# A change to a kernel

A Trainium2 kernel in raw Bass. Each change is traced through the code before it is run; then its result is given, and at the end why.

## The inputs

From the reference program:

~~~python
kernel_name = 'mk_xattn_seq_d1_seqx_r4_0bd340'
~~~

The reference program's inputs, by name, type and shape:

~~~text
x: float32 [8, 112, 256]
ctx_1024: float32 [8, 375, 256]
L0_xattn_W_qkv: float32 [768, 256]
L0_xattn_b_qkv: float32 [768]
L0_xattn_W_o: float32 [256, 256]
L0_xattn_b_o: float32 [256]
L0_xattn_ln_gamma: float32 [256]
L0_xattn_ln_beta: float32 [256]
~~~

## The kernel

This version passes the check below. Parts that the changes do not touch are left out, as marked.

~~~python
from contextlib import ExitStack
import numpy as np
import concourse.bass as bass
from concourse import mybir
F32 = mybir.dt.float32
F32R = mybir.dt.float32r
ACT = mybir.ActivationFunctionType
ALU = mybir.AluOpType
AX_X = mybir.AxisListType.X
B, Q, KV, D, H, DK = 8, 112, 375, 256, 16, 16
EPS = 1e-5
PART = 128
EC = D // PART
NC = 3
KC = KV // NC
KVP = KV + 1
NP = H // 2
NG = H // 4
UNITS = NG * NC
GB = 3
VW = DK + 1
SIDES = 2 * DK
KROW = NP * KVP
Q_STACKS = ((0, 1), (1, 3), (3, 6), (6, B))
NQ = len(Q_STACKS)
# ... lines 26 to 71 stand in the diff
    _i, _u = divmod(_n, UNITS)
    MAX_HEADS.append(range(_h, min(B * H, _h + (FIRST_HEADS[_i] if _i < len(FIRST_HEADS) else HEADS)[_u])))
assert MAX_HEADS[-1].stop == B * H
def build(nc, x_nat, xT, ctxT, wT, woT, b_cols, bv_cols, b_o, gamma, beta, out):
    ctx = ExitStack()
    with ctx:
        def sb(name, shape, dt=F32):
            return ctx.enter_context(nc.sbuf_tensor(name, shape, dt))
        def sem(name):
            return ctx.enter_context(nc.semaphore(name))
# ... lines 82 to 95 left out
        q_hl = sb("q_hl", [PART, 2, 2, GB, Q], F32R)
        q_stack = [sb(f"q_stack{k}", [PART, 2, NP, b1 - b0, Q], F32R) for k, (b0, b1) in enumerate(Q_STACKS)]
        x_hl = (q_stack[3][:, :, :, :, :].rearrange("p s a b q -> p (s a b q)")[:, 0:2 * EC * B * Q]
                .rearrange("p (s e n) -> p s e n", s=2, e=EC))
        v_sb = [sb(f"v_sb{i}", [PART, NC, H, VW]) for i in range(VR)]
        ident = sb("ident", [PART, PART])
        bqk = sb("bqk", [PART, 4])
        bv = sb("bv", [PART, EC])
        bo_rows = sb("bo_rows", [Q, D])
# ... lines 105 to 116 stand in the diff
        z = [sb(f"z{i}", [Q, D]) for i in range(2)]
        stats = sb("stats", [Q, 6])
        mv = [sb(f"mv{i}", [Q, 2]) for i in range(2)]
        var_eps = sb("var_eps", [Q, 1])
        minus_half = sb("minus_half", [Q, 1])
        rstd = sb("rstd", [Q, 1])
        yo = [sb(f"yo{i}", [Q, D]) for i in range(2)]
# ... lines 124 to 129 left out
        bqk_in, bv_in, const_in, xb_in = sem("bqk_in"), sem("bv_in"), sem("const_in"), sem("xb_in")
        w_in = [sem(f"w_in{k}") for k in range(3)]
        x_in = [sem(f"x_in{g}") for g in range(NQ)]
        c_in = [sem(f"c_in{i}") for i in range(2)]
        q_in = [[sem(f"q_in{k}_{side}") for side in range(2)] for k in range(NQ)]
        k_in = [[sem(f"k_in{i}_{t}") for t in range(2)] for i in range(3)]
        shift_in = [sem(f"shift_in{i}") for i in range(2)]
        half_in = [sem(f"half_in{t}") for t in range(2)]
        stored = [sem(f"stored{i}") for i in range(2)]
        w_hi, w_lo, wv_lo, x_hi, x_lo = sem("w_hi"), sem("w_lo"), sem("wv_lo"), sem("x_hi"), sem("x_lo")
        c_hi, c_lo, c_pad = sem("c_hi"), sem("c_lo"), sem("c_pad")
        ident_clear, ident_ready = sem("ident_clear"), sem("ident_ready")
        pv_clear = sem("pv_clear")
        k_ones = [sem(f"k_ones{i}") for i in range(3)]
        q_clear = [sem(f"q_clear{k}") for k in range(NQ)]
        v_ones, bv_ready = sem("v_ones"), sem("bv_ready")
        m_full = [sem(f"m_full{i}") for i in range(len(JOBS))]
        q_hi, q_lo, k_hi, k_lo = sem("q_hi"), sem("q_lo"), sem("k_hi"), sem("k_lo")
# ... lines 148 to 154 stand in the diff
        bias_ready, xb_ready = sem("bias_ready"), sem("xb_ready")
        z_ready, stats_ready, mv_ready = sem("z_ready"), sem("stats_ready"), sem("mv_ready")
        half_ready, var_ready = sem("half_ready"), sem("var_ready")
        half_taken, half_norm, half_normT = sem("half_taken"), sem("half_norm"), sem("half_normT")
        last_scaled, last_ready = sem("last_scaled"), sem("last_ready")
        rstd_ready, y_ready, y_scaled, yo_ready = sem("rstd_ready"), sem("y_ready"), sem("y_scaled"), sem("yo_ready")
        W_ORDER = (1, 0, 2)
        WIDE = UNITS * (B - 2) + HALF
# ... lines 163 to 168 left out
        def q_stack_of(b):
            return [b0 <= b < b1 for b0, b1 in Q_STACKS].index(True)
        def m_job(*job):
            m = [job in jobs for jobs in JOBS].index(True)
            return m, JOBS[m].index(job)
# ... lines 174 to 180 stand in the diff
            "OT": lambda b: (o_norm_ready, b + 1),
            "ONT": lambda b: (o_normT_ready, b + 1),
            "OUT": lambda b: (z_ready, b + 1),
            "OT_HALF": lambda k: (half_norm, k + 1),
            "ONT_HALF": lambda k: (half_normT, k + 1),
        }
        def wait_full(eng, *job):
            m, n = m_job(*job)
            eng.wait_ge(m_full[m], n + 1)
            return m_bank[m]
# ... lines 191 to 198 left out
        def stack_q(queue, k, side):
            n = Q_STACKS[k][1] - Q_STACKS[k][0]
            queue.wait_ge(q_hi, 2 * k + 2)
            queue.wait_ge(q_lo, 2 * k + 2)
            queue.wait_ge(q_clear[k], 1)
            for slot, part in enumerate((0, 0, 1)):
                first = SPREAD * DK * side + slot
                to = q_stack[k][first:first + SPREAD * (DK - 1) + 1:SPREAD, side, :, :, :]
                at = 64 * side
                queue.dma_start(
                    to.rearrange("d a b q -> d a (b q)").bitcast(F32),
                    q_parts(k)[at:at + 64, part, :, 0:n, :].rearrange("r t b q -> r t (b q)").bitcast(F32)
                ).then_inc(q_in[k][side], 16)
        block = ctx.enter_context(nc.Block())
        @block.sync
        def _(sp):
# ... lines 215 to 217 left out
            def load_x(k):
                sp.dma_start(x_raw[:, :, q_rows(k)], xsrc[:, :, q_rows(k)]).then_inc(x_in[k], 16)
            def load_context(b):
                if b >= 2:
                    sp.wait_ge(c_lo, b - 1)
                sp.dma_start(c_raw[b % 2][:, :, 0:KV], csrc[:, :, b, :]).then_inc(c_in[b % 2], 16)
            def load_w(k):
                sp.dma_start(w_raw[:, :, k * D:(k + 1) * D], wsrc[:, :, k * D:(k + 1) * D]).then_inc(w_in[k], 16)
# ... lines 226 to 229 left out
            load_context(1)
            load_x(1)
            load_x(2)
            load_x(3)
            load_context(2)
            def stack_k(b, t):
# ... lines 236 to 242 stand in the diff
                    last = SPREAD * (SIDES - 1) + slot
                    sp.dma_start(
                        k_stack[b % 3][slot:last + 1:SPREAD, HP * t:HP * (t + 1), :].rearrange("r a n -> r (a n)")
                        .bitcast(F32),
                        k_hl[b % 2][:, part, t, :].bitcast(F32)).then_inc(k_in[b % 3][t], 16)
            def store(b):
                if b < B - 1:
                    sp.wait_ge(yo_ready, b + 1)
                else:
                    sp.wait_ge(last_ready, 1)
                sp.dma_start(out[b], yo[b % 2][:, :]).then_inc(stored[b % 2], 16)
            stack_k(0, 0)
            stack_q(sp, 0, 0)
            stack_k(0, 1)
            load_context(3)
            for t in range(2):
# ... lines 259 to 280 stand in the diff
        @block.gpsimd
        def _(pool):
            nc.gpsimd.memset(q_stack[0][:].bitcast(F32), 0.0).then_inc(q_clear[0], 1)
            nc.gpsimd.memset(k_stack[0][:].bitcast(F32), 1.0).then_inc(k_ones[0], 1)
            nc.gpsimd.memset(k_stack[1][:].bitcast(F32), 1.0).then_inc(k_ones[1], 1)
            at = slice(2 * D, 3 * D)
            pool.wait_ge(w_hi, W_ORDER.index(2) + 1)
            nc.gpsimd.tensor_tensor(w_hl[1][:, :, at], w_raw[:, :, at], w_hl[0][:, :, at].bitcast(F32),
                                    op=ALU.subtract).then_inc(wv_lo, 1)
# ... lines 290 to 295 left out
            nc.gpsimd.memset(q_stack[1][:].bitcast(F32), 0.0).then_inc(q_clear[1], 1)
            def context_lo(b):
                pool.wait_ge(c_hi, b + 1)
                nc.gpsimd.tensor_tensor(c_hl[b % 2][:, 1, :, :], c_raw[b % 2][:, :, :],
                                        c_hl[b % 2][:, 0, :, :].bitcast(F32), op=ALU.subtract).then_inc(c_lo, 1)
            pool.wait_ge(c_lo, 2)
            context_lo(2)
            nc.gpsimd.memset(k_stack[2][:].bitcast(F32), 1.0).then_inc(k_ones[2], 1)
            pool.wait_ge(x_lo, 2)
            for k in range(2, NQ):
                pool.wait_ge(x_hi, k + 1)
# ... lines 307 to 313 stand in the diff
            for tile, source in ((bo_rows, b_o), (g_rows, gamma), (be_rows, beta)):
                pool.dma_start(tile[:], source.partition_broadcast(Q)).then_inc(const_in, 16)
            pool.wait_ge(x_lo, NQ)
            pool.dma_start(xb[:, :, :], x_nat.rearrange("b q d -> q b d")).then_inc(xb_in, 16)
            def clear_q():
                for t in range(2):
                    wait_full(pool, "Q", 3, t)
                for side in range(2):
                    for a in range(NP):
                        last = nc.gpsimd.memset(q_stack[3][:, side, a, :, :].bitcast(F32), 0.0)
                last.then_inc(q_clear[3], 1)
            def subtract_k(b, t):
# ... lines 326 to 335 stand in the diff
            def inverse_deviation(b):
                pool.wait_ge(mv_ready, b + 1)
                if b < B - 1:
# ... lines 339 to 343 left out
            def scale_rows(b):
# ... lines 345 to 347 left out
                nc.gpsimd.tensor_scalar(yo[b % 2][:, :], z[b % 2][:, :], mv[b % 2][:, 0:1], rstd[:, 0:1],
                                        op0=ALU.subtract, op1=ALU.mult).then_inc(y_ready, 1)
                pool.wait_ge(y_ready, b + 1)
                nc.gpsimd.tensor_tensor(yo[b % 2][:, :], yo[b % 2][:, :], g_rows[:, :],
                                        op=ALU.mult).then_inc(y_scaled, 1)
# ... lines 353 to 372 stand in the diff
        @block.scalar
        def _(act):
            wsrc = wT.rearrange("(e p) n -> p e n", p=PART)
            def load_w(k):
                act.dma_start(w_raw[:, :, k * D:(k + 1) * D], wsrc[:, :, k * D:(k + 1) * D]).then_inc(w_in[k], 16)
# ... lines 378 to 382 left out
            def w_hi_part(k):
                act.wait_ge(w_in[k], 16)
                nc.scalar.copy(w_hl[0][:, :, k * D:(k + 1) * D], w_raw[:, :, k * D:(k + 1) * D]).then_inc(w_hi, 1)
            def context_hi(b):
                act.wait_ge(c_in[b % 2], 16 * (b // 2 + 1))
# ... lines 388 to 394 stand in the diff
                if k >= 2:
                    for side in range(2):
                        act.wait_ge(q_in[k - 1][side], 48)
                n = Q_STACKS[k][1] - Q_STACKS[k][0]
                nc.scalar.activation(q_parts(k)[:, 0, t, 0:n, :],
                                     src[:, 0:q_width(k)].rearrange("p (b q) -> p b q", b=n),
                                     ACT.Identity,
                                     bias=bqk[:, t:t + 1]).then_inc(q_hi, 1)
            def k_hi_part(b, t):
                src = wait_full(act, "K", b, t)
                if b >= 2:
                    act.wait_ge(k_in[(b - 2) % 3][t], 48 * ((b - 2) // 3 + 1))
                nc.scalar.activation(k_hl[b % 2][:, 0, t, :], src[:, 0:KVP], ACT.Identity,
                                     bias=bqk[:, 2 + t:3 + t]).then_inc(k_hi, 1)
            def take_k(b, t):
                src = wait_full(act, "K", b, t)
                if b > AHEAD:
                    act.wait_ge(k_lo, 2 * (b - 1) + t + 1)
                nc.scalar.activation(k_full[:, t, :], src[:, 0:KVP], ACT.Identity,
                                     bias=bqk[:, 2 + t:3 + t]).then_inc(k_taken, 1)
                act.wait_ge(k_taken, 2 * (b - AHEAD) + t + 1)
                act.wait_ge(k_in[(b - 2) % 3][t], 48 * ((b - 2) // 3 + 1))
                nc.scalar.copy(k_hl[b % 2][:, 0, t, :], k_full[:, t, :]).then_inc(k_hi, 1)
            def v_part(b, n):
                src = wait_full(act, "V", b, n)
                if b >= VR:
                    act.wait_ge(pv_done, NG * (b - VR + 1))
                else:
                    act.wait_ge(v_ones, b + 1)
                c0, chunks = (0, 2) if n == 0 else (2, 1)
                nc.scalar.copy(v_sb[b % VR][0:KC, c0:c0 + chunks, :, 0:DK],
                               src[0:KC, 0:chunks * D].rearrange("p (c h d) -> p c h d", c=chunks, h=H)
                               ).then_inc(v_ready, 1)
# ... lines 428 to 438 left out
            for n in range(2):
                v_part(0, n)
            x_hi_part(1)
            for t in range(2):
                k_hi_part(1, t)
            context_hi(2)
            for t in range(2):
                q_hi_part(1, t)
            v_part(1, 0)
            for k in range(2, NQ):
# ... lines 449 to 468 stand in the diff
                act.wait_ge(pv_done, NG * (b + 1))
                if b >= 2:
                    m, n = m_job("OT", b - 2)
                    act.wait_ge(m_full[m], n + 1)
                nc.scalar.copy(o_raw[b % 2][:, :], pv_bank[:, 0:NG * Q]).then_inc(o_raw_ready, 1)
            def take_half(k):
                b = B - 1
                act.wait_ge(pv_done, NG * b + NG // 2 * (k + 1))
                if k == 0:
                    wait_full(act, "OT", b - 2)
                at = slice(NG // 2 * Q * k, NG // 2 * Q * (k + 1))
                nc.scalar.copy(o_raw[b % 2][:, at], pv_of(b, NG // 2 * k)[:, at]).then_inc(half_taken, 1)
            def take_half_t(k):
                src = wait_full(act, "ONT_HALF", k)
                nc.scalar.copy(o_normT[(B - 1) % 2][:, k, :], src[:, 0:Q]).then_inc(half_normT, 1)
            def take_o_norm_t(b, *job):
                src = wait_full(act, *job)
                if job[0] == "MT":
                    act.wait_ge(shift_ready, job[1] + 2)
                nc.scalar.copy(o_normT[b % 2][:, :, :],
                               src[:, 0:EC * Q].rearrange("p (k q) -> p k q", k=EC)).then_inc(o_normT_ready, 1)
            for i in range(B):
                for u in range(UNITS):
                    n = UNITS * i + u
                    act.wait_ge(st_full, n + 1)
                    if n >= PR:
                        act.wait_ge(pv_done, (n - PR) // NC + 1)
                    nc.scalar.activation(
                        p_tile[0:KC, n % PR, :, :],
                        st_of(n)[0:KC, 0:4 * Q].rearrange("p (j q) -> p j q", j=4),
# ... lines 499 to 529 stand in the diff
            take_half_t(1)
        @block.vector
        def _(dve):
# ... lines 533 to 536 left out
            def x_lo_part(k):
                dve.wait_ge(x_hi, k + 1)
                at = q_rows(k)
                nc.vector.tensor_tensor(x_hl[:, 1, :, at], x_raw[:, :, at], x_hl[:, 0, :, at].bitcast(F32),
                                        op=ALU.subtract).then_inc(x_lo, 1)
            def w_lo_part(k):
                dve.wait_ge(w_hi, W_ORDER.index(k) + 1)
                at = slice(k * D, (k + 1) * D)
                nc.vector.tensor_tensor(w_hl[1][:, :, at], w_raw[:, :, at], w_hl[0][:, :, at].bitcast(F32),
                                        op=ALU.subtract).then_inc(w_lo, 1)
            def context_lo(b):
                dve.wait_ge(c_hi, b + 1)
                nc.vector.tensor_tensor(c_hl[b % 2][:, 1, :, :], c_raw[b % 2][:, :, :],
                                        c_hl[b % 2][:, 0, :, :].bitcast(F32), op=ALU.subtract).then_inc(c_lo, 1)
            def q_lo_part(k, t):
                m, _ = m_job("Q", k, t)
                dve.wait_ge(q_hi, 2 * k + t + 1)
                n = Q_STACKS[k][1] - Q_STACKS[k][0]
                nc.vector.scalar_tensor_tensor(
                    out=q_parts(k)[:, 1, t, 0:n, :],
                    in0=m_bank[m][:, 0:q_width(k)].rearrange("p (b q) -> p b q", b=n),
                    scalar=bqk[:, t:t + 1], in1=q_parts(k)[:, 0, t, 0:n, :].bitcast(F32),
                    op0=ALU.add, op1=ALU.subtract).then_inc(q_lo, 1)
            def k_lo_part(b, t):
                m, _ = m_job("K", b, t)
                dve.wait_ge(k_hi, 2 * b + t + 1)
                nc.vector.scalar_tensor_tensor(
                    out=k_hl[b % 2][:, 1, t, :], in0=m_bank[m][:, 0:KVP], scalar=bqk[:, 2 + t:3 + t],
                    in1=k_hl[b % 2][:, 0, t, :].bitcast(F32), op0=ALU.add, op1=ALU.subtract).then_inc(k_lo, 1)
            def bias_rows():
                src = wait_full(dve, "BIAS")
                dve.wait_ge(const_in, 48)
                nc.vector.tensor_tensor(bo_rows[:, :], src[0:Q, 0:D], bo_rows[:, :], op=ALU.add).then_inc(bias_ready, 1)
# ... lines 570 to 576 left out
            for t in range(2):
                q_lo_part(0, t)
            context_lo(1)
# ... lines 580 to 582 left out
            for t in range(2):
                k_lo_part(1, t)
            def head_max(n):
                b, h = n // H, n % H
# ... lines 587 to 614 stand in the diff
                dve.wait_ge(rden_ready, b + 1)
                nc.vector.tensor_tensor(o_norm[b % 2][:, :, :], src[:, :, 0:DK],
                                        rden[:, :, :].to_broadcast([Q, H, DK]), op=ALU.mult
                                        ).then_inc(o_norm_ready, 1)
            def layer_norm(b):
                src = wait_full(dve, "OUT", b)
                dve.wait_ge(xb_ready, b + 1)
                if b >= 2:
                    dve.wait_ge(y_ready, b - 1)
                nc.vector.tensor_tensor(z[b % 2][:, :], src[0:Q, D:2 * D], xb[:, b, :], op=ALU.add).then_inc(z_ready, 1)
                dve.wait_ge(z_ready, b + 1)
                nc.vector.bn_stats(stats[:, :], z[b % 2][:, :]).then_inc(stats_ready, 1)
                dve.wait_ge(stats_ready, b + 1)
                nc.vector.bn_aggr(mv[b % 2][:, :], stats[:, :]).then_inc(mv_ready, 1)
# ... lines 629 to 631 left out
                    last = nc.vector.tensor_copy(bv_rows[:, e, :], bv[:, e:e + 1].to_broadcast([PART, Q]))
                last.then_inc(bv_ready, 1)
            for n in range(EARLY_HEADS):
# ... lines 635 to 685 stand in the diff
                nc.vector.reciprocal(rden[:, at, :], src[:, :, DK:VW]).then_inc(rden_ready, 1)
                dve.wait_ge(rden_ready, B + k)
                nc.vector.tensor_tensor(o_norm[(B - 1) % 2][:, at, :], src[:, :, 0:DK],
                                        rden[:, at, :].to_broadcast([Q, H // 2, DK]), op=ALU.mult
                                        ).then_inc(half_norm, 1)
            normalise_half(0)
            layer_norm(B - 2)
            normalise_half(1)
            b = B - 1
            last = wait_full(dve, "OUT", b)[0:Q, D:2 * D]
# ... lines 696 to 704 left out
            nc.vector.scalar_tensor_tensor(out=yo[b % 2][:, :], in0=last, scalar=mv[b % 2][:, 0:1],
                                           in1=g_rows[:, :], op0=ALU.subtract, op1=ALU.mult).then_inc(last_scaled, 1)
# ... lines 707 to 711 left out
        def _(pe):
# ... lines 713 to 729 left out
            def q_project(k, t):
                dst, full = claim("Q", k, t)
                project(dst[:, 0:q_width(k)], lambda a, e: w_hl[a][:, e, t * PART:(t + 1) * PART],
                        lambda a, e: x_hl[:, a, e, q_rows(k)],
                        ((x_hi, k + 1), (w_hi, w_split(0))), (x_lo, k + 1), (w_lo, w_split(0))).then_inc(full, 1)
            def k_project(b, t):
                dst, full = claim("K", b, t)
# ... lines 737 to 749 left out
            def scores_for_max(n):
                b, h = n // H, n % H
                if h % (H // 2) == 0:
                    pe.wait_ge(k_in[b % 3][h // (H // 2)], 48 * (b // 3 + 1))
                k = q_stack_of(b)
                if h < 2 and b == Q_STACKS[k][0]:
                    pe.wait_ge(q_in[k][h], 48)
                if n >= MR:
                    pe.wait_ge(max_read, n - MR + 1)
                side = h % 2
                nc.tensor.matmul(mx_bank[n % MR][0:Q, 0:KVP],
                                 q_stack[k][:, side, q_pair(h // 2), b - Q_STACKS[k][0], :],
# ... lines 762 to 776 stand in the diff
                qk = q_stack_of(i)
# ... lines 778 to 784 stand in the diff
                elif n < WIDE + len(wide_ring):
                    pe.wait_ge(max_read, B * H)
                else:
                    pe.wait_ge(exp_done, n - len(wide_ring) + 1)
                for k in range(2):
                    last = nc.tensor.matmul(st_of(n)[0:KC, k * 2 * Q:(k + 1) * 2 * Q],
                                            k_stack[i % 3][:, 2 * g + k, c * KC:(c + 1) * KC],
                                            q_stack[qk][:, :, q_pair(2 * g + k), i - Q_STACKS[qk][0], :], start=True, stop=True)
                last.then_inc(st_full, 1)
            def values(b, g, chunks=range(NC)):
                pe.wait_ge(exp_done, UNITS * b + NC * g + chunks[-1] + 1)
                if g == 0 and chunks[0] == 0:
                    pe.wait_ge(v_ready, 2 * b + 2)
# ... lines 798 to 809 left out
            def transpose_o(b):
                dst, full = claim("OT", b)
                pe.wait_ge(o_raw_ready, b + 1)
                for g in range(NG):
                    last = nc.tensor.transpose(dst[0:Q, g * PART:(g + 1) * PART],
                                               o_raw[b % 2][:, g * Q:(g + 1) * Q], ident[:, :])
                last.then_inc(full, 1)
# ... lines 817 to 823 left out
            def transpose_o_norm(b):
                dst, full = claim("ONT", b)
                norm_columns(dst, b).then_inc(full, 1)
            def out_project(b):
                dst, full = claim("OUT", b)
                pe.wait_ge(o_normT_ready, b + 1)
                for k in range(EC):
                    last = nc.tensor.matmul(dst[0:Q, D:2 * D], o_normT[b % 2][:, k, :], wo[:, k, :],
                                            start=(k == 0), stop=(k == EC - 1))
                last.then_inc(full, 1)
            def transpose_half(k):
                dst, full = claim("OT_HALF", k)
# ... lines 836 to 841 left out
            def residual():
                dst, _ = claim("OUT", B - 1)
                pe.wait_ge(max_read, B * H)
                pe.wait_ge(xb_ready, B)
                nc.tensor.matmul(dst[0:Q, D:2 * D], ident[0:Q, 0:Q], xb[:, B - 1, :], start=True, stop=False)
            def transpose_norm_half(k):
                dst, full = claim("ONT_HALF", k)
                pe.wait_ge(half_norm, k + 1)
                flat = o_norm[(B - 1) % 2][:, :, :].rearrange("q h d -> q (h d)")
                nc.tensor.transpose(dst[:, 0:Q], flat[:, k * PART:(k + 1) * PART], ident[0:Q, 0:Q]).then_inc(full, 1)
# ... lines 852 to 858 left out
            def bias_of_values():
                pe.wait_ge(bv_ready, 1)
                dst, full = claim("BIAS")
# ... lines 862 to 885 left out
            pe.wait_ge(v_ready, 4)
            pe.wait_ge(pv_clear, 1)
            for i in range(B):
                for u in range(UNITS):
# ... lines 890 to 898 left out
                            values(*divmod(group, NG))
                    if i == 0:
                        for kind, *at in FIRST_JOBS.get(u, ()):
# ... lines 902 to 923 stand in the diff
                        transpose_o_norm(B - 2)
                    if u == UNITS - 1 and i == B - 1:
                        transpose_half(0)
# ... lines 927 to 936 stand in the diff
            transpose_norm_half(0)
            values(B - 1, NG - 1, range(NC - 1))
            values(B - 1, NG - 1, range(NC - 1, NC))
# ... lines 940 to 972 left out
~~~

## The check

Each version is built for the chip and then run in the instruction-level simulator with its race detector on. The run must end, and the outputs must be finite and agree with the reference within bounds. A version can fail by a data race, a semaphore race, a deadlock, NaN or inf, wrong values, a read of memory that it has not written, or a refusal by the build. The simulator fills memory that was never written with NaN and refuses most reads of bytes that still belong to an earlier tile. The race detector takes semaphore waits and drains, with what follows from them, as order. Queue order serves between TensorE's matmuls and transposes, except in the row-tile case below; on another engine it does not order a compute instruction's write after an earlier compute instruction's read, whatever the distance. It also counts as data races, when nothing orders them, two engines on one PSUM bank and 32-partition quadrant, reads included; two matmuls from different row tiles of one tiling mode into one bank and quadrant; and two Pool instructions in which different Q7 cores both read or both write the same 16 partitions, the cores being counted from each operand's start partition. A wait on an engine's compute instruction covers its earlier compute instructions. Most reads of SBUF or PSUM bytes last written under another tensor's name are refused, padding included.

## Change 1, to the kernel above

~~~diff
--- before.py
+++ after.py
@@ -26,46 +26,45 @@
 HP = NP // 2
 SPREAD = PART // SIDES
 PRODUCTS = ((0, 0), (0, 1), (1, 0))
-AHEAD = 3
+AHEAD = 2
 VR = AHEAD + 1
 PR = 3 * NC
 MR = 3
-U_OUT, U_OT, U_BIAS, U_Q = 2, 6, 1, 2
-U_K = (3, 5)
-U_V = ((11, 11, 11), (11, 11, 11), (10, 11, 9))
+U_OUT, U_OT, U_BIAS, U_Q = 2, 6, 1, 1
+U_K = ((4, 6), (3, 5))
+U_V = ((9, 10, 11), (10, 11, 9))
 HALF = UNITS // 2
-NORM_WITH = {3: 0, 4: 1, 5: 2, 6: 4, 7: 5}
-U_MT = (11, 11, 8, 8, 8, 8, 7)
-U_NEGATE = (10, 10, 7, 7, 7, 7, 6)
+NORM_WITH = {3: 0, 4: 1, 5: 2, 6: 3, 7: 5}
+U_MT = (10, 8, 8, 8, 8, 8, 8)
 EARLY_HEADS = 14
-EARLY_JOBS = {1: ("Q", 1, 0), 3: ("Q", 1, 1), 5: ("V", 1, 0), 7: ("V", 1, 1), 9: ("MT", 0, 0), 10: ("V", 1, 2),
-              11: ("K", 2, 0), 13: ("K", 2, 1)}
-FIRST_JOBS = {1: (("MT", 0, 1), ("V", 2, 0)), 2: (("V", 2, 1),), 3: (("V", 2, 2),), 4: (("Q", 2, 0),), 5: (("Q", 2, 1),)}
-FIRST_K = (6, 8)
+EARLY_JOBS = {1: ("Q", 1, 0), 3: ("Q", 1, 1), 5: ("V", 1, 0), 7: ("V", 1, 1), 9: ("MT", 0, 0), 10: ("V", 1, 2)}
+FIRST_JOBS = {1: (("MT", 0, 1),), 7: (("Q", 2, 0),), 8: (("Q", 2, 1),)}
 S0_JOBS = [("Q", 0, 0), ("K", 1, 0), ("V", 1, 0), ("MT", 0, 0)]
 S1_JOBS = [("Q", 0, 1), ("K", 1, 1), ("V", 1, 1)]
-M0_JOBS = [("K", 0, 0), ("V", 0, 0), ("Q", 1, 0), ("K", 2, 0), ("V", 2, 0), ("Q", 2, 0)]
-M1_JOBS = [("K", 0, 1), ("V", 0, 1), ("Q", 1, 1), ("K", 2, 1), ("MT", 0, 1), ("V", 2, 1), ("Q", 2, 1)]
+M0_JOBS = [("K", 0, 0), ("V", 0, 0), ("Q", 1, 0)]
+M1_JOBS = [("K", 0, 1), ("V", 0, 1), ("Q", 1, 1), ("MT", 0, 1)]
 for _i in range(B - AHEAD):
     if _i == 1:
         M1_JOBS.append(("BIAS",))
-    if _i in (1, 2):
-        M1_JOBS.append(("Q", 3, _i - 1))
+    if _i in (2, 3):
+        M0_JOBS.append(("Q", 3, _i - 2))
     if _i >= 3:
         M1_JOBS.append(("OUT", _i - 3))
     M0_JOBS.append(("K", _i + AHEAD, 0))
     M1_JOBS.append(("K", _i + AHEAD, 1))
+    if _i == 0:
+        M0_JOBS.append(("Q", 2, 0))
+        M1_JOBS.append(("Q", 2, 1))
     if _i >= 1:
         M1_JOBS.append(("OT", _i - 1))
-    (M1_JOBS if _i < 2 else M0_JOBS).append(("MT", _i + 1))
+    (M1_JOBS if _i == 0 else M0_JOBS).append(("MT", _i + 1))
     M0_JOBS.append(("V", _i + AHEAD, 0))
     M1_JOBS.append(("V", _i + AHEAD, 1))
-M0_JOBS += [("OT", 4), ("MT", 6), ("OT", 5), ("OT", 6), ("OT_HALF", 0), ("ONT_HALF", 0)]
-M1_JOBS += [("OUT", 2), ("ONT", 3), ("OUT", 3), ("OUT", 4), ("MT", 7), ("OUT", 5), ("ONT", 6), ("OUT", 6), ("OT_HALF", 1),
-            ("ONT_HALF", 1)]
+M0_JOBS += [("OT", 5), ("MT", 7), ("OT", 6), ("OT_HALF", 0), ("ONT_HALF", 0)]
+M1_JOBS += [("OUT", 3), ("ONT", 4), ("OUT", 4), ("OUT", 5), ("ONT", 6), ("OUT", 6), ("OT_HALF", 1), ("ONT_HALF", 1)]
 JOBS = (M0_JOBS, M1_JOBS, S0_JOBS, S1_JOBS, [("OUT", B - 1)])
-HEADS = (2, 1, 1, 2, 1, 2, 1, 1, 2, 1, 2, 1)
-FIRST_HEADS = ((2, 1, 2, 2, 2, 2, 2, 2, 2, 1, 1, 1), (1, 1, 2, 1, 2, 1, 2, 2, 2, 1, 2, 1), (2, 1, 2, 1, 2, 2, 2, 1, 1, 1, 2, 1))
+HEADS = (2, 2, 2, 1, 2, 1, 2, 1, 1, 1, 1, 0)
+FIRST_HEADS = ((2, 1, 2, 2, 2, 2, 2, 2, 2, 2, 2, 1),)
 MAX_HEADS = []
 for _n in range(B * UNITS):
     _h = MAX_HEADS[-1].stop if MAX_HEADS else EARLY_HEADS
@@ -105,12 +104,10 @@
         g_rows = sb("g_rows", [Q, D])
         be_rows = sb("be_rows", [Q, D])
         mx = [sb(f"mx{i}", [Q, 2, NP]) for i in range(2)]
-        neg_m = [sb(f"neg_m{i}", [Q, 2, 2, NP], F32R) for i in range(2)]
-        shift = [sb(f"shift{i}", [2 * 2 * NP, Q], F32R) for i in range(2)]
+        shift = [sb(f"shift{i}", [2 * NP, 2, Q], F32R) for i in range(2)]
         o_raw = [sb(f"o_raw{i}", [PART, NG * Q]) for i in range(2)]
         bv_rows = o_raw[1][:, 0:EC * Q].rearrange("p (e q) -> p e q", e=EC)
-        neg_half = [sb(f"neg_half{t}", [Q, 2, 2, HP], F32R) for t in range(2)]
-        shift_half = [sb(f"shift_half{t}", [2 * NP, Q], F32R) for t in range(2)]
+        shift_half = [sb(f"shift_half{t}", [NP, 2, Q], F32R) for t in range(2)]
         rden = sb("rden", [Q, H, 1])
         o_norm = [sb(f"o_norm{i}", [Q, H, DK]) for i in range(2)]
         o_normT = [sb(f"o_normT{i}", [PART, EC, Q]) for i in range(2)]
@@ -148,7 +145,7 @@
         k_taken = sem("k_taken")
         v_ready = sem("v_ready")
         max_full, max_read = sem("max_full"), sem("max_read")
-        neg_hi, neg_ready, shift_ready = sem("neg_hi"), sem("neg_ready"), sem("shift_ready")
+        shift_hi, shift_ready = sem("shift_hi"), sem("shift_ready")
         st_full, exp_done, pv_done = sem("st_full"), sem("exp_done"), sem("pv_done")
         o_raw_ready, rden_ready = sem("o_raw_ready"), sem("rden_ready")
         o_norm_ready, o_normT_ready = sem("o_norm_ready"), sem("o_normT_ready")
@@ -174,7 +171,7 @@
         last_read = {
             "Q": lambda k, t: (q_lo, 2 * k + t + 1),
             "K": lambda b, t: (k_lo, 2 * b + t + 1) if b < AHEAD else (k_taken, 2 * (b - AHEAD) + t + 1),
-            "V": lambda b, n: (v_ready, 2 * b + n + 1),
+            "V": lambda b, n: (v_ready, 2 * b + 1 + (n if b <= AHEAD else 1 - n)),
             "BIAS": lambda: (bias_ready, 1),
             "MT": lambda b, *half: ((o_normT_ready, NORM_WITH[b] + 1) if b in NORM_WITH else
                                     (shift_ready, half[0] + 1 if b == 0 else b + 2)),
@@ -236,7 +233,7 @@
                 sp.wait_ge(k_hi, 2 * b + t + 1)
                 sp.wait_ge(k_lo, 2 * b + t + 1)
                 if b >= 3:
-                    sp.wait_ge(st_full, UNITS * (b - 3) + UNITS // 2 * (t + 1))
+                    sp.wait_ge(st_full, UNITS * (b - 2))
                 else:
                     sp.wait_ge(k_ones[b], 1)
                 for slot, part in enumerate((0, 1, 0)):
@@ -259,22 +256,31 @@
                 stack_k(1, t)
             for side in range(2):
                 stack_q(sp, 1, side)
-            for t in range(2):
-                stack_k(2, t)
-            load_context(4)
+            def stack_shift(b):
+                k = q_stack_of(b)
+                to = q_stack[k][:, :, :, b - Q_STACKS[k][0], :].rearrange("p s a q -> p (s a) q")
+                sp.wait_ge(shift_ready, b + 2)
+                for part in range(2):
+                    row = SPREAD * (part + 1) - 1
+                    sp.dma_start(to[row:row + 1, :, :].bitcast(F32),
+                                 shift[b % 2][:, part, :].bitcast(F32)).then_inc(shift_in[b % 2], 16)
             for i in range(B):
-                if i >= 1 and i + AHEAD - 1 < B:
-                    stack_k(i + AHEAD - 1, 1)
                 if i + AHEAD + 2 < B:
                     load_context(i + AHEAD + 2)
-                if i in (1, 3):
+                if i == 4:
                     for side in range(2):
-                        stack_q(sp, 2 if i == 1 else 3, side)
-                if 3 <= i <= 5:
+                        stack_q(sp, 3, side)
+                if i + AHEAD < B:
+                    for t in range(2):
+                        stack_k(i + AHEAD, t)
+                if i + 1 < B:
+                    stack_shift(i + 1)
+                if i == 0:
+                    for side in range(2):
+                        stack_q(sp, 2, side)
+                if i >= 3:
                     store(i - 3)
-                if i + AHEAD < B:
-                    stack_k(i + AHEAD, 0)
-            for b in range(3, B):
+            for b in range(B - 3, B):
                 store(b)
             for i in range(2):
                 sp.wait_ge(stored[i], 16 * (B // 2))
@@ -307,7 +313,6 @@
                 at = q_rows(k)
                 nc.gpsimd.tensor_tensor(x_hl[:, 1, :, at], x_raw[:, :, at], x_hl[:, 0, :, at].bitcast(F32),
                                         op=ALU.subtract).then_inc(x_lo, 1)
-            context_lo(3)
             nc.gpsimd.memset(q_stack[2][:].bitcast(F32), 0.0).then_inc(q_clear[2], 1)
             for tile, source in ((bv, bv_cols), (wo, woT.rearrange("(e p) n -> p e n", p=PART))):
                 pool.dma_start(tile[:], source).then_inc(bv_in, 16)
@@ -326,10 +331,10 @@
                 pool.wait_ge(k_hi, 2 * b + t + 1)
                 nc.gpsimd.tensor_tensor(k_hl[b % 2][:, 1, t, :], k_full[:, t, :], k_hl[b % 2][:, 0, t, :].bitcast(F32),
                                         op=ALU.subtract).then_inc(k_lo, 1)
-            def bias_into_x():
+            def bias_into_x(half):
                 pool.wait_ge(bias_ready, 1)
                 pool.wait_ge(xb_in, 16)
-                for b in range(B):
+                for b in range(B // 2 * half, B // 2 * (half + 1)):
                     nc.gpsimd.tensor_tensor(xb[:, b, :], xb[:, b, :], bo_rows[:, :], op=ALU.add).then_inc(xb_ready, 1)
             pool.wait_ge(const_in, 48)
             pool.wait_ge(half_ready, 1)
@@ -353,20 +358,21 @@
                 pool.wait_ge(y_scaled, b + 1)
                 nc.gpsimd.tensor_tensor(yo[b % 2][:, :], yo[b % 2][:, :], be_rows[:, :],
                                         op=ALU.add).then_inc(yo_ready, 1)
-            for i in range(B):
-                if 3 <= i <= 5:
+            for i in range(B - AHEAD):
+                if i >= 1 and i + AHEAD + 1 < B:
+                    context_lo(i + AHEAD + 1)
+                for t in range(2):
+                    subtract_k(i + AHEAD, t)
+                if i == 0:
+                    context_lo(AHEAD + 1)
+                if i in (1, 2):
+                    bias_into_x(i - 1)
+                if i == 3:
+                    clear_q()
+                if i >= 3:
                     inverse_deviation(i - 3)
                     scale_rows(i - 3)
-                if i + AHEAD + 1 < B:
-                    context_lo(i + AHEAD + 1)
-                if i == 1:
-                    bias_into_x()
-                if i + AHEAD < B:
-                    for t in range(2):
-                        subtract_k(i + AHEAD, t)
-                if i == 2:
-                    clear_q()
-            for b in range(3, B - 1):
+            for b in range(B - AHEAD - 3, B - 1):
                 inverse_deviation(b)
                 scale_rows(b)
             inverse_deviation(B - 1)
@@ -388,7 +394,7 @@
                 if b < 2:
                     act.wait_ge(c_pad, b + 1)
                 else:
-                    wait_full(act, "V", b - 2, 1)
+                    wait_full(act, "V", b - 2, 1 if b - 2 <= AHEAD else 0)
                 nc.scalar.copy(c_hl[b % 2][:, 0, :, :], c_raw[b % 2][:, :, :]).then_inc(c_hi, 1)
             def q_hi_part(k, t):
                 src = wait_full(act, "Q", k, t)
@@ -449,20 +455,13 @@
                 x_hi_part(k)
             def stack_shift_half(t):
                 act.wait_ge(shift_ready, t + 1)
-                for side in range(2):
-                    act.dma_start(q_stack[0][SPREAD - 1:2 * SPREAD:SPREAD, side, t:NP:2, 0, :].bitcast(F32),
-                                  shift_half[t][NP * side:NP * (side + 1), :].bitcast(F32)).then_inc(half_in[t], 16)
-            def stack_shift(b):
-                k = q_stack_of(b)
-                act.wait_ge(shift_ready, b + 2)
-                act.dma_start(q_stack[k][SPREAD - 1:2 * SPREAD:SPREAD, :, :, b - Q_STACKS[k][0], :]
-                              .rearrange("l s a q -> l (s a) q").bitcast(F32),
-                              shift[b % 2][:, :].bitcast(F32)).then_inc(shift_in[b % 2], 16)
+                to = q_stack[0][:, :, :, 0, :].rearrange("p s a q -> p (s a) q")
+                for part in range(2):
+                    row = SPREAD * (part + 1) - 1
+                    act.dma_start(to[row:row + 1, t:2 * NP:2, :].bitcast(F32),
+                                  shift_half[t][:, part, :].bitcast(F32)).then_inc(half_in[t], 16)
             stack_shift_half(0)
             v_part(1, 1)
-            context_hi(3)
-            for t in range(2):
-                k_hi_part(2, t)
             act.wait_ge(w_lo, 2)
             act.wait_ge(wv_lo, 1)
             def take_o(b):
@@ -499,31 +498,28 @@
                         ACT.Exp, scale=float(DK) ** -0.5).then_inc(exp_done, 1)
                     if u == 1 and i == 0:
                         stack_shift_half(1)
-                    if u in (2, 3) and i == 0:
-                        v_part(2, u - 2)
-                    if u in (4, 5) and i == 0:
-                        q_hi_part(2, u - 4)
-                    if u == U_Q and i in (1, 2):
-                        q_hi_part(3, i - 1)
+                    if u == U_Q and i in (2, 3):
+                        q_hi_part(3, i - 2)
                     if u == (1 if i < B - 1 else 3) and i >= 1:
                         take_o(i - 1)
                     if u == (6 if i == 0 else 2) and i + AHEAD + 1 < B:
                         context_hi(i + AHEAD + 1)
-                    if u in (FIRST_K if i == 0 else U_K) and i + AHEAD < B:
-                        take_k(i + AHEAD, (FIRST_K if i == 0 else U_K).index(u))
+                    if u in U_K[min(i, 1)] and i + AHEAD < B:
+                        take_k(i + AHEAD, U_K[min(i, 1)].index(u))
+                    if u in (7, 8) and i == 0:
+                        q_hi_part(2, u - 7)
                     if i + 1 < B and u == min(U_MT[i] + 1, UNITS - 1):
-                        stack_shift(i + 1)
                         if i + 1 in NORM_WITH:
                             take_o_norm_t(NORM_WITH[i + 1], "MT", i + 1)
-                    if u == 5 and i == 5:
-                        take_o_norm_t(3, "ONT", 3)
+                    if u == 4 and i == 6:
+                        take_o_norm_t(4, "ONT", 4)
                     if u == 8 and i == B - 1:
                         take_o_norm_t(B - 2, "ONT", B - 2)
                     if u == 9 and i == B - 1:
                         take_half(0)
                     if i + AHEAD < B:
                         for n in range(2):
-                            if u == U_V[min(i, 2)][n + 1]:
+                            if u == U_V[min(i, 1)][n + 1]:
                                 v_part(i + AHEAD, n)
             take_half_t(0)
             take_half(1)
@@ -587,28 +583,18 @@
                 dve.wait_ge(max_full, n + 1)
                 nc.vector.tensor_reduce(mx[b % 2][:, h % 2, q_pair(h // 2):q_pair(h // 2) + 1], mx_bank[n % MR][0:Q, 0:KV],
                                         axis=AX_X, op=ALU.max, negate=True).then_inc(max_read, 1)
-            def negate_half(t):
-                dve.wait_ge(max_read, H // 2 * (t + 1))
-                src = mx[0][:, :, t:NP:2]
-                hi = neg_half[t][:, :, 0, :]
-                nc.vector.tensor_tensor(hi, src, src, op=ALU.max).then_inc(neg_hi, 1)
-                dve.wait_ge(neg_hi, t + 1)
-                nc.vector.tensor_tensor(neg_half[t][:, :, 1, :], src, hi.bitcast(F32), op=ALU.subtract).then_inc(neg_ready, 1)
-            def negate(b):
-                dve.wait_ge(max_read, H * (b + 1))
-                hi = neg_m[b % 2][:, 0, :, :]
-                nc.vector.tensor_tensor(hi, mx[b % 2][:, :, :], mx[b % 2][:, :, :], op=ALU.max).then_inc(neg_hi, 1)
-                dve.wait_ge(neg_hi, b + 2)
-                nc.vector.tensor_tensor(neg_m[b % 2][:, 1, :, :], mx[b % 2][:, :, :], hi.bitcast(F32),
-                                        op=ALU.subtract).then_inc(neg_ready, 1)
+            def split_shift(src, to, n):
+                nc.vector.tensor_copy(to[:, 0, :], src).then_inc(shift_hi, 1)
+                dve.wait_ge(shift_hi, n)
+                nc.vector.tensor_tensor(to[:, 1, :], src, to[:, 0, :].bitcast(F32), op=ALU.subtract).then_inc(shift_ready, 1)
             def take_shift_half(t):
                 src = wait_full(dve, "MT", 0, t)
-                nc.vector.tensor_copy(shift_half[t][:, :], src[0:2 * NP, 0:Q]).then_inc(shift_ready, 1)
+                split_shift(src[0:NP, 0:Q], shift_half[t], t + 1)
             def take_shift(b):
                 src = wait_full(dve, "MT", b)
                 if b >= 3:
-                    dve.wait_ge(shift_in[b % 2], 16 * ((b - 1) // 2))
-                nc.vector.tensor_copy(shift[b % 2][:, :], src[0:2 * 2 * NP, D:D + Q]).then_inc(shift_ready, 1)
+                    dve.wait_ge(shift_in[b % 2], 32 * ((b - 1) // 2))
+                split_shift(src[0:2 * NP, D:D + Q], shift[b % 2], b + 2)
             def normalise(b):
                 src = wait_full(dve, "OT", b)[0:Q, :].rearrange("p (h c) -> p h c", h=H)
                 nc.vector.reciprocal(rden[:, :, :], src[:, :, DK:VW]).then_inc(rden_ready, 1)
@@ -635,51 +621,39 @@
                 head_max(n)
                 if n - 4 in range(2):
                     q_lo_part(1, n - 4)
-                if n == H // 2 - 1:
-                    negate_half(0)
                 if n == H // 2 + 1:
                     take_shift_half(0)
-                if n == 12:
-                    k_lo_part(2, 0)
             for i in range(B):
                 for u in range(UNITS):
                     heads = MAX_HEADS[UNITS * i + u]
                     for n in heads[:1]:
                         head_max(n)
-                    if u == 0 and i == 0:
-                        k_lo_part(2, 1)
                     if u == 1 and i == 0:
                         take_shift_half(1)
-                    if u in (5, 6) and i == 0:
-                        q_lo_part(2, u - 5)
-                    if u == U_Q + 1 and i in (1, 2):
-                        q_lo_part(3, i - 1)
+                    if u in (8, 9) and i == 0:
+                        q_lo_part(2, u - 8)
+                    if u == U_Q + 1 and i in (2, 3):
+                        q_lo_part(3, i - 2)
                     if u == 0 and i == 1:
                         take_bv()
                     if u == U_BIAS and i == 1:
                         bias_rows()
-                    if u == U_OUT and 3 <= i <= 5:
-                        layer_norm(i - 3)
-                    if i + 1 < B and u == U_NEGATE[i]:
-                        negate(i + 1)
+                    if u == U_OUT and i >= 3:
+                        layer_norm(i - 3 if i < B - 1 else B - 3)
                     if i + 1 < B and u == U_MT[i]:
                         take_shift(i + 1)
-                    if u == U_OT and 1 <= i <= 4:
+                    if u == U_OT and 1 <= i <= 5:
                         normalise(i - 1)
-                    if u == 4 and i in (5, 6):
-                        normalise(i - 1)
+                    if u == 4 and i == 6:
+                        normalise(5)
+                    if u == 6 and i == 6:
+                        layer_norm(4)
                     if u == 5 and i == B - 1:
                         normalise(B - 2)
-                    if u == 7 and i == 5:
-                        layer_norm(3)
-                    if u == 10 and i in (5, 6):
-                        layer_norm(i - 1)
                     if u == 5 and i == B - 2:
                         nc.vector.memset(mx_bank[2][:, :], 0.0).then_inc(pv_clear, 1)
                     for n in heads[1:]:
                         head_max(n)
-                    if u == 0 and i == 0:
-                        negate_half(1)
             def normalise_half(k):
                 src = wait_full(dve, "OT_HALF", k)[0:Q, 0:H // 2 * PART // 4].rearrange("p (h c) -> p h c", h=H // 2)
                 at = slice(H // 2 * k, H // 2 * (k + 1))
@@ -762,15 +736,15 @@
                                  k_stack[b % 3][:, h // 2, :], start=True, stop=True).then_inc(max_full, 1)
             def transpose_max_half(t):
                 dst, full = claim("MT", 0, t)
-                pe.wait_ge(neg_ready, t + 1)
-                nc.tensor.transpose(dst[0:2 * NP, 0:Q], neg_half[t][:, :, :, :].rearrange("q s l a -> q (s l a)").bitcast(F32),
+                pe.wait_ge(max_read, H // 2 * (t + 1))
+                nc.tensor.transpose(dst[0:NP, 0:Q], mx[0][:, :, :].rearrange("q s a -> q (s a)")[:, t:2 * NP:2],
                                     ident[0:Q, 0:Q]).then_inc(full, 1)
             def transpose_max(b):
                 dst, full = claim("MT", b)
-                pe.wait_ge(neg_ready, b + 2)
+                pe.wait_ge(max_read, H * (b + 1))
                 if b in NORM_WITH:
                     norm_columns(dst, NORM_WITH[b])
-                nc.tensor.transpose(dst[0:2 * 2 * NP, D:D + Q], neg_m[b % 2][:, :, :, :].rearrange("q l s a -> q (l s a)").bitcast(F32),
+                nc.tensor.transpose(dst[0:2 * NP, D:D + Q], mx[b % 2][:, :, :].rearrange("q s a -> q (s a)"),
                                     ident[0:Q, 0:Q]).then_inc(full, 1)
             def shifted_scores(i, u):
                 n, g, c = UNITS * i + u, u // NC, u % NC
@@ -778,7 +752,7 @@
                 if i == 0 and u % HALF == 0:
                     pe.wait_ge(half_in[u // HALF], 32)
                 if i >= 1 and u == 0:
-                    pe.wait_ge(shift_in[i % 2], 16 * ((i + 1) // 2))
+                    pe.wait_ge(shift_in[i % 2], 32 * ((i + 1) // 2))
                 if n < WIDE + 2:
                     if n >= 2:
                         pe.wait_ge(exp_done, n - 1)
@@ -902,22 +876,22 @@
                             projects[kind](*at)
                     if u == U_BIAS and i == 1:
                         bias_of_values()
-                    if u == U_Q and i in (1, 2):
-                        q_project(3, i - 1)
-                    if u == U_OUT and 3 <= i <= 5:
-                        out_project(i - 3)
-                    if u == U_OT and 1 <= i <= 4:
+                    if u == U_Q and i in (2, 3):
+                        q_project(3, i - 2)
+                    if u == U_OUT and i >= 3:
+                        out_project(i - 3 if i < B - 1 else B - 3)
+                    if u == U_OT and 1 <= i <= 5:
                         transpose_o(i - 1)
-                    if u == 4 and i in (5, 6):
-                        transpose_o(i - 1)
-                    if u == 4 and i == 5:
-                        transpose_o_norm(3)
+                    if u == 3 and i == 6:
+                        transpose_o_norm(4)
+                    if u == 4 and i == 6:
+                        transpose_o(5)
+                    if u == 6 and i == 6:
+                        out_project(4)
                     if i + 1 < B and u == U_MT[i]:
                         transpose_max(i + 1)
-                    if u == 7 and i == 5:
-                        out_project(3)
-                    if u == 10 and i >= 5:
-                        out_project(i - 1)
+                    if u == 10 and i == B - 1:
+                        out_project(B - 2)
                     if u == 5 and i == B - 1:
                         transpose_o(B - 2)
                     if u == 8 and i == B - 1:
@@ -927,10 +901,10 @@
                         residual()
                     if i + AHEAD < B:
                         for t in range(2):
-                            if u == (FIRST_K if i == 0 else U_K)[t]:
+                            if u == U_K[min(i, 1)][t]:
                                 k_project(i + AHEAD, t)
                         for c in range(NC):
-                            if u == U_V[min(i, 2)][c]:
+                            if u == U_V[min(i, 1)][c]:
                                 v_project(i + AHEAD, c)
                     for h in heads[1:]:
                         scores_for_max(h)
~~~

### Trace

1. The hunks in order.
- Constants: `AHEAD` 3→2, so `VR` = 3. New `U_K`, `U_V`, `U_MT`, `NORM_WITH`, bank job lists, `HEADS`, `FIRST_HEADS`.
- Tiles: `neg_m` and `neg_half` go; `shift` is [16, 2, Q], `shift_half` [8, 2, Q].
- Semaphores: `shift_hi` replaces `neg_hi` and `neg_ready`.
- `last_read["V"]` is reversed for b > 2.
- `stack_k` waits `st_full` ≥ 12(b−2).
- Sync loop reordered; `stack_shift` moves there with two DMAs on `shift_in`.
- Pool: early `context_lo(3)` dropped; `bias_into_x` halved; loop reordered.
- Scalar: `context_hi` wait changed; `stack_shift_half` rewritten; early K2 and context 3 dropped; loop slots moved.
- Vector: `split_shift` replaces the negates; early K2 parts dropped; loop slots moved.
- Tensor: transposes read `mx` directly; the `shift_in` wait becomes 32 per batch; job slots moved.

2. Head schedule. From 14, batch i=0 has running stops 16, 17, 19, 21, 23, 25, 27, 29, 31, 33, 35, 36. `HEADS` sums to 16 with running sums 2, 4, 6, 7, 9, 10, 12, 13, 14, 15, 16, 16. Batches i=1 to 6 start at 36 + 16(i−1), so i=6 starts at 116: u0 116–117, u1 118–119, u2 120–121, u3 122, u4 123–124, u5 125, u6 126–127. The assert on 128 holds.

3. Do the job lists match Tensor issue order?
- i=0: M0 gets K2,0 (u4), Q2,0 (u7), V2,0 (u9–10). M1 gets MT0,1 (u1), K2,1 (u6), Q2,1 (u8), MT1 (u10), V2,1 (u11).
- i=3: M0 gets Q3,1 (u1), K5,0, MT4, V5,0. M1 gets OUT0 (u2), K5,1, OT2, V5,1 (u9).
- i=6, 7: M1 gets OUT3, ONT4, OUT4, OUT5, ONT6, OUT6. M0 gets OT5, MT7, OT6 and, at i=7 u11, OT_HALF 0.

All agree with the lists. The body of `claim` is left out.

4. `v_ready` order. For b=2, `v_part` n=0 runs at u10 and n=1 at u11, giving counts 5 and 6 = 2b+1+n. For b=3, n=1 runs at u9 and n=0 at u11, giving 7 and 8, as `1 - n` states. `context_hi(b)` waits on the V job issued last in each case, which covers every Tensor read of `c_hl[b % 2]`. With `VR` = 3, `v_part(3, 1)` waits `pv_done` ≥ 4, the end of batch 0. The `v_ones` producer is left out.

5. Tensor now reads `mx` under the name `head_max` writes. `transpose_max(1)` at u10 waits `max_read` ≥ 32, reached at u9. `transpose_max(2)` at i=1 u8 needs 48, reached at u6. `transpose_max(7)` needs 128, reached at i=6 u6. Can a later write overtake the read? Head 32 writes `mx[0]` after `max_full` ≥ 33, a matmul issued after MT0,1. Head 48 writes `mx[1]` after `max_full` ≥ 49, issued after MT1. The waits on later Tensor instructions order both.

6. Shift layout and counts. `mx` flattened as `(s a)` gives 16 partitions after the transpose, and the DMA writes them to `(s a)` of row 3 (hi) and row 7 (lo). The halves use `t:2 * NP:2` on both sides. `split_shift` has one PSUM input and writes both parts before `shift_ready`. Its `shift_hi` waits run 1, 2, then b+2. `shift_in[1]` stands at 32 after b=1 and 64 after b=3; Tensor waits 32 at i=1 and 64 at i=3; Vector waits 32 at b=3. Each wait is for the full count of the DMAs issued so far. Scalar reads the shared MT bank only after `act.wait_ge(shift_ready, job[1] + 2)`, which follows the second Vector read.

7. K2 now goes through `take_k` and `subtract_k`. `k_lo` counts 1–4 come from Vector and 5 onward from Pool. Could Pool's increment meet the wait for 4? K2,0 is issued after V1,1, which follows K1,1 in S1 with `last_read` (`k_lo`, 4), so Pool's increment comes later. `take_k(2, t)` waits `k_in[0][t]` ≥ 48 before overwriting `k_hl[0]`. `stack_k(3, t)` waits `st_full` ≥ 12, after all reads of `k_stack[0]`.

8. Deadlock search on Sync and Pool.
- `stack_shift(1)` needs `take_shift(1)` at u10, which does not need `stack_q(sp, 2, …)`; head 48 first needs that stack at i=1 u7.
- `context_hi(3)` precedes `take_k(2, 1)` at u6, and Pool runs `context_lo(3)` after `subtract_k(2, 1)`.
- `clear_q` at Pool i=3 waits on Q3,1 (i=3 u1); `stack_q(sp, 3, …)` at Sync i=4 feeds head 96 at i=4 u7.
- `layer_norm(3)` waits `y_ready` ≥ 2, given at Pool i=4.

No cycle appears.

9. Output ring reuse. `normalise(5)` at i=6 u4 writes `o_norm[1]` after OT5, which follows MT6's read of it. `take_o_norm_t(5)` waits on MT7, issued after OUT3 read `o_normT[1]`. `o_normT_ready` rises in batch order 0 to 6.

10. An unchanged line with moved neighbours: `if u == 5 and i == B - 2: nc.vector.memset(mx_bank[2][:, :], 0.0)`. It carries no wait. Which read of `mx_bank[2]` comes last before it? `head_max(n)` reads `mx_bank[n % MR][0:Q, 0:KV]`, and 125 = 3·41 + 2, so head 125 is the last user of bank 2.

In the passing code the batches ended at 34, 52, 70, 87, 104 and 121, which put head 125 at i=6 u3. `normalise(5)` followed at u4 with `dve.wait_ge(rden_ready, b + 1)`, a wait on a later Vector instruction, and that wait covered the read before the memset.

11. In the new schedule the Vector queue at i=6 runs head 123, `normalise(5)`, head 124, head 125, then the memset. At u5 no other condition fires: `U_OUT` is 2, `U_MT[6]` is 8, `layer_norm(4)` is at u6, and `normalise(B - 2)` belongs to i=7. The only wait between `normalise(5)` and the memset is on `max_full`, which orders the Tensor write of head 125 before the reduce but says nothing of the reduce finishing. No `max_read` ≥ 126 wait precedes the memset. The Trainium skill, "VectorE: DVE Perf Modes", states that the per-op DRAIN is a start-to-start gap and no visibility fence, and the check does not accept Vector queue order for a write after a read. The memset covers every byte the reduce reads. This pair is unordered on every schedule.

12. Space shrinks by one `v_sb` tile and the negate tiles. The strided fp32 transpose input starts at partition 0 and steps whole elements; the DMAs move F32 to F32 without a cast.

13. Forecast. The build should succeed and batches 0 to 5 should run in order. The one certain fault lies at i=6 u5, where the Vector memset of `mx_bank[2]` follows the reduce of head 125 on that bank with nothing ordering them. The race detector is expected to report it as a data race. An earlier fault in the omitted lines is possible but not shown.

Verdict before the run: it fails with a data race (chance of passing: 6 in 100).

### Result

The version failed with a data race.

~~~text
RaceCondition: Single-core race (core 0)
WRITE(mx_bank2) without proper synchronization with prior op READ(mx_bank2) which is DVE instruction #193, but this WRITE is only synchronized with DVE instructions through #190.
Prior Instruction I-1349 : DVE TensorReduce wait:S[max_full]>=126 out=[dt.float32@mx1_set+13:[[16, 112], [1, 1]]] in=[dt.float32@mx_bank2_set:[[512, 112], [1, 375]]] op=AluOpType.max axis=AxisListType.X negate=True  update:S[max_read]++1
Current Instruction I-1350 : DVE Memset out=[dt.float32@mx_bank2_set:[[512, 128], [1, 512]]] mode=Const constant=0  update:S[pv_clear]++1
  F
~~~

## Trying a fix

Step 11 found this fault. The READ is head 125's reduce (I-1349, `max_full` at 126); the WRITE is the `mx_bank[2]` memset (I-1350), synchronised only through DVE #190, short of #193. One repair is a wait for `max_read` at 126 before the memset.

~~~diff
--- before.py
+++ after.py
@@ -652,4 +652,5 @@
                         normalise(B - 2)
                     if u == 5 and i == B - 2:
+                        dve.wait_ge(max_read, B * H - 2)
                         nc.vector.memset(mx_bank[2][:, :], 0.0).then_inc(pv_clear, 1)
                     for n in heads[1:]:
~~~

`B * H - 2` is 126, exactly the count that head 125's completed reduce gives. That reduce is already issued, so the wait cannot block, and heads 126 and 127 increment only after it. No space or count changes. The remaining risk is a second fault hidden behind this one in batches 6 and 7, where left-out Tensor lines place the wide score ring and the last value groups; the printed waits there look consistent. Chance of passing: 80 in 100.

The patched version passed the check.

The run confirms that a completion count of 126 before the memset closes the race and that no second fault in batches 6 and 7 stops this check; the patched version was not run on a chip. The patch cures the fault. It gives up only a start of the memset before head 125's reduce has finished. So "cannot block" holds only in the sense that the wait cannot deadlock: it can hold the Vector queue until that reduce completes. The forecast's remark on left-out Tensor lines was a guess at what they hold.

## Why change 1 failed

The rule is the check's, and the message applies it: off TensorE, queue order does not order a compute instruction's write after an earlier compute instruction's read.

The same memset stands without a wait in the original kernel. There head 125 ran at u=3, and the `rden_ready` wait of `normalise(5)` at u=4 covered its read.

Harm on a chip is not settled: the Trainium skill, "VectorE: DVE Perf Modes", measures stale same-engine reads after writes, not writes after reads.

The trace in hindsight. Steps 10 and 11 decided it, building on the head count of step 2. The recount gives the same numbers: i=6 starts at 116 with head 125 at u5, and the old batches end at 34, 52, 70, 87, 104 and 121.

Step 12 is incomplete: `shift` and `shift_half` double their row from Q to 2·Q elements, which the dropped `v_sb` tile outweighs.

The DRAIN citation in step 11 rests on read-after-write measurements; the check's own rule carried the finding. Steps 3 and 7 leaned on the unprinted `claim`, and step 4 left the `v_ones` producer open. The trace named no second fault. The patched version differs from the failing one by a single wait before the memset, which settles step 13's doubt about the omitted lines for this check, not for the chip.

To carry over. When a change shifts loop slots on an engine other than TensorE, recount what now stands before each unchanged write that has no wait of its own, such as a memset of a reused PSUM bank. Find the wait or drain that orders the last read of those bytes before the write, since the old cover may have been a neighbour's wait.
